# Attention layers alternating with sorted top-two expert mixtures on eight sequences

A Trainium2 kernel in raw Bass, and a series of changes to it. Each change is traced through the code, then its result is given.

The kernel runs four layers on eight sequences in two phases, each an attention layer followed by a layer that ends in a mixture of experts. In a mixture the pool queue scatters token rows into `sorted_u`, the sync queue loads row groups into `XT` and expert weights into `W1`, and the tensor, scalar and vector queues take 46 tiles (two halves of `NTL` = 23) through `hidden`, `outputs` and `evacuate`. The scalar queue's `store` writes each tile from one of six `Yb` slots to `sorted_y`, the pool's `gather` fetches rows into eight `Yg` slots, and the vector queue's `combine` adds them to `X`. In phase 0 the second half's tile loop also starts the next attention layer through `fill`. Counting semaphores such as `y_out`, `y_in`, `mixed`, `evacuated` and `hid_act` order the queues.

## The inputs

The reference program's inputs, by name, type and shape:

~~~text
L0_attn_a_x: float32 [8, 256, 128]
L0_attn_a_Wq: float32 [128, 128]
L0_attn_a_bq: float32 [128]
L0_attn_a_Wk: float32 [128, 128]
L0_attn_a_bk: float32 [128]
L0_attn_a_Wv: float32 [128, 128]
L0_attn_a_bv: float32 [128]
L0_attn_a_Wo: float32 [128, 128]
L0_attn_a_bo: float32 [128]
L0_attn_b_Wq: float32 [128, 128]
L0_attn_b_Wk: float32 [128, 128]
L0_attn_b_Wv: float32 [128, 128]
L0_attn_b_Wo: float32 [128, 128]
L0_ffn_ln1_w: float32 [128]
L0_ffn_ln1_b: float32 [128]
L0_ffn_ln2_w: float32 [128]
L0_ffn_ln2_b: float32 [128]
L0_ffn_w_qkv: float32 [128, 384]
L0_ffn_b_qkv: float32 [384]
L0_ffn_w_o: float32 [128, 128]
L0_ffn_b_o: float32 [128]
L0_ffn_w_gate: float32 [128, 8]
L0_ffn_w1: float32 [8, 128, 512]
L0_ffn_b1: float32 [8, 512]
L0_ffn_w2: float32 [8, 512, 128]
L0_ffn_b2: float32 [8, 128]
~~~

## The kernel

This version passes the check below. Parts that the changes do not touch are left out, as marked.

~~~python
import concourse.bass as bass
from concourse import mybir
from contextlib import ExitStack
F32 = mybir.dt.float32
F32R = mybir.dt.float32r
U32 = mybir.dt.uint32
ALU = mybir.AluOpType
ACT = mybir.ActivationFunctionType
AX = mybir.AxisListType
P = 128
D = 128
NB = 8
T = 256
TT = T // P
NT = NB * TT
H = 16
HD = D // H
SL = 32
HG = P // SL
NG = H // HG
NP = H // 2
SHIFT = 27
E = 8
FF = 512
FC = FF // P
BLK = 512
NBLK = NB * T // BLK
BT = BLK // P
EPS = 1e-5
SCALE = float(HD) ** -0.5
LAYERS = ["rope", "ffn", "cov", "ffn"]
EXP_SCALE = {"rope": SCALE, "ffn": SCALE, "cov": 1.0 / HD}
KB = 3
ROUND = float(1 << 23)
VB = 4
NFOLD = 1
HB = NB // 2
GROUPS = HB * TT * 2
NTL = (GROUPS * P + E * (P - 1)) // P
NAT = 2 * NTL
LEAD = 3
LAG = 4
NXG, NW, NGB, NY, NYG = 2, 7, 5, 6, 8
XG = 4
GROUP = [(half * NTL + i, min(XG, NTL - i)) for half in range(2) for i in range(0, NTL, XG)]
NGRP = len(GROUP)
GROUP_OF = {first: q for q, (first, _) in enumerate(GROUP)}
class Event:
    def __init__(self, sem, per):
        self.sem = sem
        self.per = per if isinstance(per, dict) else {k: per for k in LAYERS}
    def after(self, layer, b, k=None):
        per = self.per.get(LAYERS[layer], 0)
        return sum(NB * self.per.get(LAYERS[l], 0) for l in range(layer)) + b * per + (per if k is None else k)
class BlockEvent:
    def __init__(self, sem, per, n=NBLK):
        self.sem = sem
        self.per = per
        self.n = n
    def after(self, ph, j, k=None):
        return (ph * self.n + j) * self.per + (self.per if k is None else k)
def need(eng, event, layer, b, k=None):
    v = event.after(layer, b, k)
    if v > 0:
        eng.wait_ge(event.sem, v)
class Bank:
    def __init__(self):
        self.free = None
    def take(self, eng):
        if self.free is not None:
            need(eng, *self.free)
    def give(self, event, layer, b, k=None):
        self.free = (event, layer, b, k)
class Ring:
# ... lines 75 to 78 left out
    def take(self, eng, key):
# ... lines 80 to 83 left out
        return i
    def give(self, key, event, layer, b, k=None):
        self.banks[self.place[key]].give(event, layer, b, k)
def build(nc, d, out):
    ctx = ExitStack()
    with ctx:
        def sb(name, shape, dt=F32):
            return ctx.enter_context(nc.sbuf_tensor(name, shape, dt))
# ... lines 92 to 95 left out
        def sem(name):
            return ctx.enter_context(nc.semaphore(name))
        def event(name, per):
            return Event(sem(name), per)
        X = sb("X", [P, NB, TT, D])
# ... lines 101 to 124 left out
        Y = sb("Y", [P, TT, D])
        Z = sb("Z", [P, TT, D])
        Zhl = sb("Zhl", [P, 2, 2, TT, D], F32R)
        ZT = sb("ZT", [P, 2, T], F32R)
        QKV = sb("QKV", [P, 3, TT, D])
# ... lines 130 to 134 left out
        KQ = sb("KQ", [P, 2, KB, NG, T], F32R)
        KT, QT = KQ[:, 0], KQ[:, 1]
        M = sb("M", [P, 2, TT, H])
        MT = sb("MT", [2 * HG, 2, 2, T], F32R)
        Vx = sb("Vx", [P, VB, TT, H, SL])
        Pr = sb("Pr", [P, 2, HG, TT, T])
        G = sb("G", [P, NGB, FC, P])
        OT = sb("OT", [P, 2, T])
# ... lines 143 to 150 left out
        U = sb("U", [P, NB, TT, D])
        UT = sb("UT", [P, T])
        XT = sb("XT", [P, NXG, XG, D])
        XTT = sb("XTT", [P, 2, XG, P])
        Yb = sb("Yb", [P, NY, D])
        Yg = sb("Yg", [P, NYG, D])
        OH = sb("OH", [P, NT, 2, E])
        SH = sb("SH", [P, NT, 2])
# ... lines 159 to 170 left out
        SLOT = sb("SLOT", [P, 2, GROUPS], U32)
        past = sb("past", [P, NTL, E])
        npast = sb("npast", [P, NTL])
        EID = sb("EID", [P, 2, NTL], U32)
        sorted_u = [nc.dram_tensor(f"sorted_u{k}", (NTL * P, D), F32).ap() for k in range(2)]
        sorted_y = [nc.dram_tensor(f"sorted_y{k}", (NTL * P, D), F32).ap() for k in range(2)]
        LG = sb("LG", [P, NB, TT, E])
# ... lines 178 to 183 left out
        WE = sb("WE", [P, NT, E])
        WT = sb("WT", [E, 2, BT, P])
        bankE = ctx.enter_context(nc.psum_tensor("bankE", [P, HG, TT, T], F32))
        bankR = ctx.enter_context(nc.psum_tensor("bankR", [P, 3, 512], F32))
        bankO = ctx.enter_context(nc.psum_tensor("bankO", [P, 512], F32))
# ... lines 189 to 199 left out
        w_cov = sem("w_cov")
        x_in = [sem(f"x_in{k}") for k in range(NXG)]
        w1_in = [sem(f"w1_in{k}") for k in range(NW)]
        y_out = [sem(f"y_out{k}") for k in range(NY)]
# ... lines 204 to 218 left out
        K_READY = {"rope": 3, "ffn": 2, "cov": 4}
        Q_READY = {"rope": 6, "ffn": 4, "cov": 8}
# ... lines 221 to 248 left out
        GAPS = 2 * BT + 1
# ... lines 250 to 252 left out
        sorted_ = BlockEvent(sem("sorted"), 13, 2)
        x_turned = BlockEvent(sem("x_turned"), 1, NGRP)
        x_copied = BlockEvent(sem("x_copied"), 1, NGRP)
        hid = BlockEvent(sem("hid"), 1, NAT)
        hid_act = BlockEvent(sem("hid_act"), FC, NAT)
        expert = BlockEvent(sem("expert"), 1, NAT)
        evacuated = BlockEvent(sem("evacuated"), 1, NAT)
        mixed = BlockEvent(sem("mixed"), 2 * TT, NB)
        weT = BlockEvent(sem("weT"), 1)
# ... lines 262 to 264 left out
        def as32(ap):
            return ap.bitcast(F32)
        def kq(layer, b):
            return (layer * NB + b) % KB
        def act_bank(*key):
            return bankE[:, ring_e.place[key]].rearrange("p k q -> p (k q)")
        def dve_bank(*key):
            return bankR[:, ring_r.place[key]]
        def sequences(ph, s):
            return [(2 * ph + x // NB, x % NB) if 0 <= x < 2 * NB else None for x in range(s - 5, s + 1)]
        STEPS = 2 * NB + 5
        FILL, DRAIN = 3, 2
        def block_of(u):
            return (u[0] // 2, u[1] // 2) if u and LAYERS[u[0]] == "ffn" and u[1] % 2 else None
        def group_at(at):
            return GROUP_OF.get(at + XG + 2) if at % NTL + XG + 2 < NTL else None
        def group_of(at):
            q = max(q for q, (first, _) in enumerate(GROUP) if first <= at)
            return q, at - GROUP[q][0]
        def own_steps(ph):
            return range(FILL if ph else 0, STEPS - DRAIN)
# ... lines 286 to 288 left out
        def _(sp):
# ... lines 290 to 308 left out
            def set_shift(layer, b, half):
                need(sp, mT_copied, layer, b, half + 1)
                for g in range(2):
                    sp.dma_start(QT[SHIFT:P:SL, kq(layer, b), 2 * half + g, :].bitcast(U32),
                                 MT[HG * g:HG * g + HG, b % 2, half, :].bitcast(U32)).then_inc(shifted[half].sem, 16)
            def load_x(ph, q):
                half, i = divmod(GROUP[q][0], NTL)
                n, k = GROUP[q][1], (ph * NGRP + q) % NXG
                if i == 0:
                    sp.wait_ge(scattered[half], 16 * GROUPS * (ph + 1))
                need(sp, x_turned, ph, q - NXG)
                sp.dma_start(XT[:, k, 0:n, :],
                             sorted_u[half][i * P:(i + n) * P, :].rearrange("(j p) d -> p j d", p=P)).then_inc(x_in[k], 16)
            def load_w(ph, at):
                half, i = divmod(at, NTL)
                k = (ph * NAT + at) % NW
                if i == 0:
                    need(sp, sorted_, ph, half)
                e = sp.value_load(EID[0:1, half, i:i + 1], min_val=0, max_val=E - 1)
                need(sp, hid_act, ph, at - NW)
                sp.dma_start(W1[:, k], d["w1b"][bass.ds(e, 1)].rearrange("o p f -> (o p) f")).then_inc(w1_in[k], 16)
            for ph in range(2):
                for s in range(STEPS):
                    u, t, a, m, n, p = sequences(ph, s)
                    if a:
                        set_shift(*a, 1)
                    if m:
                        set_shift(*m, 0)
                for at in range(NW):
                    load_w(ph, at)
                for q in range(2 * NXG):
                    load_x(ph, q)
                for at in range(NAT):
                    if at + NW < NAT:
                        load_w(ph, at + NW)
                    if group_at(at - 1) is not None and group_at(at - 1) % (NGRP // 2) < NGRP // 2 - NXG:
                        load_x(ph, group_at(at - 1) + NXG)
                    if at == NTL - XG - 1:
                        for q in range(NGRP // 2, NGRP // 2 + 2 * NXG):
                            load_x(ph, q)
            dst = out.rearrange("b (t p) d -> p b t d", p=P)
            for b in range(NB):
                need(sp, mixed, 1, b)
                sp.dma_start(dst[:, b], X[:, b]).then_inc(out_done, 16)
            sp.wait_ge(out_done, NB * 16)
        @block.tensor
        def _(pe):
            mm = nc.tensor.matmul
            turn = nc.tensor.transpose
            def head_rows(layer, b, h):
                return slice(SL * (h % HG), SL * (h % HG) + SL), kq(layer, b), h // HG
            def do_scores(layer, b, i):
                if i % 4 == 0:
                    need(pe, shifted[i // 4], layer, b)
                for h in (2 * i, 2 * i + 1):
                    ring_e.take(pe, ("S", layer, b, h))
                    rows, kb, g = head_rows(layer, b, h)
                    for z in range(TT):
                        k = mm(act_bank("S", layer, b, h)[:, z * T:z * T + T], KT[rows, kb, g, z * P:z * P + P],
                               QT[rows, kb, g, :], start=True, stop=True)
                    k.then_inc(scores.sem, 1)
# ... lines 370 to 381 left out
            def do_pv(layer, b, g, kc):
# ... lines 383 to 389 left out
                for j in range(HG):
                    k = mm(bankO[SL * j:SL * j + SL, cols], Vx[:, b % VB, kc, HG * g + j, :],
                           Pr[:, g % 2, j, kc, :], start=(g % 2 == 0 and kc == 0),
                           stop=(g % 2 == 1 and kc == TT - 1))
                if kc == TT - 1:
                    k.then_inc(pv.sem, 1)
# ... lines 396 to 414 left out
            def do_proj(layer, b):
                kind = LAYERS[layer]
                need(pe, zT_copied, layer, b)
                if b == 0 and kind == "ffn":
                    pe.wait_ge(w_ffn, 3)
                if b == 0 and kind == "cov":
                    pe.wait_ge(w_cov, 5)
                for t in range(TT):
# ... lines 423 to 487 left out
            def do_fold():
# ... lines 489 to 492 left out
                ring_r.give(("fold",), folded, 0, 0)
            def step(u, t, a, m, n, p):
                if a:
                    do_scores(*a, 0)
# ... lines 497 to 505 left out
                if a:
                    do_mT(*a, 1)
                if a and LAYERS[a[0]] == "ffn" and a[1] == NB - 1:
                    do_rank(a[0] // 2, 0, 1)
                if t:
# ... lines 511 to 539 left out
                if m:
                    do_raw(*m, 4)
                if n and LAYERS[n[0]] != "rope":
                    do_kT(*n)
                if a:
# ... lines 545 to 566 left out
                if t:
                    do_wo(*t)
                if n and LAYERS[n[0]] == "rope":
                    do_qT(*n)
                if a:
                    do_pv(*a, 2, 1)
            def do_rank(ph, half, part):
                own = OH[:, half * HB * TT:(half + 1) * HB * TT].rearrange("p n k e -> p (n k e)")
                if part == 0:
                    need(pe, gated, ph, 2 * half + 1)
# ... lines 577 to 587 left out
            def turn_x(ph, q):
                x = ph * NGRP + q
                pe.wait_ge(x_in[x % NXG], 16 * (x // NXG + 1))
                ring_e.take(pe, ("x", ph, q))
                for j in range(GROUP[q][1]):
# ... lines 593 to 595 left out
            def hidden(ph, at):
                n = ph * NAT + at
                q, j = group_of(at)
                if j == 0:
                    need(pe, x_copied, ph, q)
                pe.wait_ge(w1_in[n % NW], 16 * (n // NW + 1))
                ring_e.take(pe, ("hid", ph, at))
                for c in range(FC):
                    k = mm(act_bank("hid", ph, at)[:, c * P:c * P + P], W1[:, n % NW, c * P:c * P + P],
                           XTT[:, (ph * NGRP + q) % 2, j, :], start=True, stop=True)
                k.then_inc(hid.sem, 1)
                ring_e.give(("hid", ph, at), hid_act, ph, at)
            def outputs(ph, at):
# ... lines 609 to 618 left out
                k.then_inc(expert.sem, 1)
                ring_r.give(("out", ph, at), evacuated, ph, at)
            def do_weT(ph, j):
                need(pe, gated, ph, j)
# ... lines 623 to 634 left out
            def drain(ph, i):
                layer = 2 * ph + 1
                if i == 1:
                    do_uT(layer, NB - 2)
                if i == 4:
                    do_gate(layer, NB - 2)
                    do_uT(layer, NB - 1)
                if i == 6:
                    do_gate(layer, NB - 1)
                if i == 9:
                    do_rank(ph, 1, 0)
                if i == 10:
                    do_rank(ph, 1, 1)
                if i in (12, 16):
                    do_weT(ph, i // 4 - 1)
                if i in (15, 19):
                    do_b2(ph, (i - 3) // 4 - 1)
            def fill(layer, i):
                if i in (7, 14):
                    do_zT(layer, i // 14)
                if i in (9, 16):
                    do_proj(layer, i // 16)
                if i in (12, 19):
                    do_kT(layer, i // 19)
                if i in (13, 21):
                    do_qT(layer, i // 21)
                if i == 20:
                    do_mT(layer, 0, 0)
                if 16 <= i <= 22:
                    do_raw(layer, 0, i - 16)
            def mixture(ph):
# ... lines 666 to 675 left out
                for half in range(2):
                    turn_x(ph, half * NGRP // 2)
                    turn_x(ph, half * NGRP // 2 + 1)
                    for at in range(half * NTL, half * NTL + LEAD):
                        hidden(ph, at)
                    for at in range(half * NTL, half * NTL + NTL):
                        if at % NTL + LEAD < NTL:
                            hidden(ph, at + LEAD)
                        outputs(ph, at)
                        if group_at(at) is not None:
                            turn_x(ph, group_at(at))
                        drain(ph, at)
                        if ph == 0:
# ... lines 689 to 691 left out
            for ph in range(2):
                for s in own_steps(ph):
                    if ph == 0 and s == 8:
                        pe.wait_ge(in_moe, 4 * 16)
                    if ph == 0 and s == 3:
                        pe.wait_ge(in_rope2, 4 * 16)
                        pe.wait_ge(ready_pool, 5)
                    step(*sequences(ph, s))
                    if s == STEPS - DRAIN - 2:
                        do_rank(ph, 0, 0)
                mixture(ph)
        @block.scalar
        def _(act):
# ... lines 705 to 749 left out
            def do_uT(layer, b):
                if LAYERS[layer] == "ffn":
# ... lines 752 to 755 left out
                    nc.scalar.activation(UT[:], act_bank("uT", layer, b)[:, 0:T], ACT.Identity, bias=lncols[:, 3:4],
                                         scale=lncols[:, 2:3]).then_inc(uT_copied.sem, 1)
            def step(u, t, a, m, n, p):
                if a:
                    do_exp(*a, 0)
                if n:
                    do_zT(*n)
                if a:
                    do_exp(*a, 1)
                    do_mT(*a, 1)
                if t:
                    do_pv(*t, 1)
                if a:
                    do_exp(*a, 2)
                    do_exp(*a, 3)
                    do_exp(*a, 4)
                if u:
                    do_uT(*u)
                if a:
                    do_exp(*a, 5)
                if n and LAYERS[n[0]] != "rope":
                    do_kT(*n)
                if a:
                    do_pv(*a, 0)
                if m:
                    do_mT(*m, 0)
                if a:
                    do_exp(*a, 6)
                if t:
                    do_onT(*t)
                if n:
                    if LAYERS[n[0]] == "rope":
                        do_kT(*n)
                    else:
                        do_qT(*n)
                if a:
                    do_exp(*a, 7)
                if block_of(u) is not None:
                    do_gate_exp(*block_of(u))
                if n and LAYERS[n[0]] == "rope":
                    do_qT(*n)
            def do_gate_exp(ph, j):
# ... lines 798 to 805 left out
            def copy_x(ph, q):
                n = GROUP[q][1]
                need(act, x_turned, ph, q)
                if q >= 2:
                    need(act, hid, ph, sum(GROUP[q - 2]) - 1)
                elif ph:
                    need(act, hid, ph - 1, sum(GROUP[q - 2 + NGRP]) - 1)
                nc.scalar.activation(XTT[:, (ph * NGRP + q) % 2, 0:n, :].rearrange("p j r -> p (j r)"),
                                     act_bank("x", ph, q)[:, 0:n * P], ACT.Identity, bias=lncols[:, 3:4],
                                     scale=lncols[:, 2:3]).then_inc(x_copied.sem, 1)
            def hidden(ph, at):
                n = ph * NAT + at
                need(act, expert, ph, at - NGB)
                need(act, hid, ph, at)
                for c in range(FC):
                    nc.scalar.activation(G[:, n % NGB, c, :], act_bank("hid", ph, at)[:, c * P:c * P + P],
                                         ACT.Gelu_apprx_tanh,
                                         bias=W1[:, n % NW, FF + c:FF + c + 1]).then_inc(hid_act.sem, 1)
            def store(ph, at):
                half, i = divmod(at, NTL)
                k = (ph * NAT + at) % NY
                if ph and i == 0:
                    need(act, mixed, ph - 1, HB * half + HB - 1)
                need(act, evacuated, ph, at)
                act.dma_start(sorted_y[half][i * P:i * P + P, :], Yb[:, k]).then_inc(y_out[k], 16)
            def drain(ph, i):
                layer = 2 * ph + 1
                if i == 1:
                    do_uT(layer, NB - 2)
                if i == 4:
                    do_uT(layer, NB - 1)
                if i == 6:
                    do_gate_exp(ph, 3)
                if i in (12, 16):
                    do_weT(ph, i // 4 - 1)
            def fill(layer, i):
                if i in (7, 14):
                    do_zT(layer, i // 14)
                if i in (12, 19):
                    do_kT(layer, i // 19)
                if i in (13, 21):
                    do_qT(layer, i // 21)
                if i == 20:
                    do_mT(layer, 0, 0)
            def mixture(ph):
                layer = 2 * ph + 1
                do_weT(ph, 0)
                do_pv(layer, NB - 1, 1)
                do_weT(ph, 1)
                do_onT(layer, NB - 1)
                for half in range(2):
                    for x in range(2):
                        copy_x(ph, half * NGRP // 2 + x)
                        hidden(ph, half * NTL + x)
                    for at in range(half * NTL, half * NTL + NTL):
                        if at % NTL + 2 < NTL:
                            hidden(ph, at + 2)
                        if group_at(at) is not None:
                            copy_x(ph, group_at(at))
                        if at >= LAG:
                            store(ph, at - LAG)
                        drain(ph, at)
                        if ph == 0:
                            fill(layer + 1, at - NTL)
                for at in range(NAT - LAG, NAT):
                    store(ph, at)
            for ph in range(2):
                for s in own_steps(ph):
                    step(*sequences(ph, s))
                mixture(ph)
        @block.vector
        def _(dve):
            v = nc.vector
            tt = v.tensor_tensor
            vones = Vx[:].rearrange("p v t (r k j) s -> p (v t r) k j s", r=2, k=2)
            v.memset(Vx[:], 0.0).then_inc(ready_dve, 1)
            dve.wait_ge(in_rope, 3 * 16)
            v.tensor_copy(ident_r[:].rearrange("p (x q) -> p x q", x=2),
                          ident[:].unsqueeze(1).broadcast_to([P, 2, P])).then_inc(w_rope, 1)
            v.tensor_copy(w_hi["rope"][:], w_qkv["rope"][:]).then_inc(w_rope, 1)
            dve.wait_ge(w_rope, 2)
# ... lines 887 to 986 left out
            def centre_w():
# ... lines 988 to 990 left out
                dve.wait_ge(w_cov, 1)
                v.tensor_scalar(wmean[:], wmean[:], 1.0 / HD, None, ALU.mult).then_inc(w_cov, 1)
                dve.wait_ge(w_cov, 2)
                tt(w, w, wmean[:].unsqueeze(2).broadcast_to([P, 2 * H, HD]), ALU.subtract).then_inc(w_cov, 1)
            def late(p):
                return p and p[0] == 2 and p[1] >= HB
            def step(gone, u, t, a, m, n, p, nxt):
                if a:
                    do_max(*a, 7)
                if a and LAYERS[a[0]] == "ffn" and a[1] == NB - 1:
                    sort_rows(a[0] // 2, 0)
                if m:
                    do_max(*m, 0)
                rope = n and LAYERS[n[0]] == "rope"
                if n:
                    do_proj(*n)
                if m:
                    do_max(*m, 1)
                if n:
                    turn(*n, 0)
                if rope:
                    rotate(*n, 1, 0)
                    rotate(*n, 1, 1)
                if m:
                    do_max(*m, 2)
                if n:
                    turn(*n, 1)
                if t:
                    divide(*t)
                if m == (0, 0):
                    do_fold()
                if m:
                    do_max(*m, 3)
                if rope:
                    rotate(*n, 0, 0)
                if m:
                    do_max(*m, 4)
                if rope:
                    rotate(*n, 0, 1)
                if late(p):
                    combine(0, p[1])
                    norm_in(*p)
                if nxt and not late(nxt):
                    norm_in(*nxt)
                if m:
                    do_max(*m, 5)
                if rope:
                    rotate(*n, 2, 0)
                    rotate(*n, 2, 1)
                if u:
                    do_gate(*u)
                if block_of(gone) is not None:
                    weigh(*block_of(gone))
                if block_of(u) is not None:
                    choose(*block_of(u))
                if m:
                    do_max(*m, 6)
                if t:
                    residual(*t)
                    norm3_in(*t)
# ... lines 1051 to 1063 left out
            def weigh(ph, j):
# ... lines 1065 to 1071 left out
                need(dve, gate_exp, ph, j)
                v.tensor_scalar(denom[:], second[:], 1.0, None, ALU.add).then_inc(gated.sem, 1)
                need(dve, gated, ph, j, k)
                tt(OH[:, js, 0, :], io, across(idx[:, :, 0]), ALU.is_equal).then_inc(gated.sem, 1)
# ... lines 1076 to 1090 left out
            def sort_rows(ph, half):
# ... lines 1092 to 1095 left out
                if ph:
                    need(dve, mixed, ph - 1, HB * half + HB - 1)
                v.tensor_scalar(ntiles[:, 0], bank[:, P:P + E], 1.0 / P, (P - 1) / (2.0 * P), ALU.mult,
                                ALU.add).then_inc(sorted_.sem, 1)
# ... lines 1100 to 1111 left out
                done(7)
                tt(rank[:], rank[:], OH[:, half * HB * TT:(half + 1) * HB * TT].rearrange("p n k e -> p (n k) e"),
                   ALU.mult).then_inc(sorted_.sem, 1)
                done(8)
# ... lines 1116 to 1122 left out
                done(12)
                v.tensor_scalar(EID[:, half], npast[:], float(E - 1), None, ALU.min).then_inc(sorted_.sem, 1)
            xt = X[:].rearrange("p b t d -> p (b t) d").rearrange("p (j t) d -> p j t d", j=NBLK)
            def add_b2(ph, j):
# ... lines 1127 to 1130 left out
            def evacuate(ph, at):
                n = ph * NAT + at
                need(dve, expert, ph, at)
                if n >= NY:
                    dve.wait_ge(y_out[n % NY], 16 * (n // NY))
                v.tensor_copy(Yb[:, n % NY], dve_bank("out", ph, at)[:, 0:D]).then_inc(evacuated.sem, 1)
            def combine(ph, b):
                need(dve, b2_added, ph, b // 2)
                for t in range(TT):
                    for k in range(2):
                        n = (ph * NB + b) * 2 * TT + 2 * t + k
                        dve.wait_ge(y_in[n % NYG], 16 * (n // NYG + 1))
                        if k:
                            need(dve, mixed, ph, b, 2 * t + 1)
                        v.scalar_tensor_tensor(X[:, b, t, :], Yg[:, n % NYG], SH[:, b * TT + t, k:k + 1], X[:, b, t, :],
                                               ALU.mult, ALU.add).then_inc(mixed.sem, 1)
            def drain(ph, i):
                layer = 2 * ph + 1
                if i == 4:
                    do_gate(layer, NB - 2)
                if i == 6:
                    do_gate(layer, NB - 1)
                    choose(ph, 3)
                if i == 8:
                    weigh(ph, 3)
                if i == 9:
                    copy_totals(ph, 1)
                if i == 10:
                    sort_rows(ph, 1)
                if i in (15, 19):
                    add_b2(ph, (i - 3) // 4 - 1)
            def fill(layer, i):
                if i == 4:
                    combine(0, 0)
                    norm_in(layer, 0)
                if i == 6:
                    combine(0, 1)
                if i in (9, 16):
                    do_proj(layer, i // 16)
                    turn(layer, i // 16, 0)
                    turn(layer, i // 16, 1)
                if i == 9:
                    norm_in(layer, 1)
                if 16 <= i <= 22:
                    do_max(layer, 0, i - 16)
                if i in (17, 20):
                    combine(0, (i - 11) // 3)
                    norm_in(layer, (i - 11) // 3)
            def mixture(ph):
                layer = 2 * ph + 1
                weigh(ph, 2)
                divide(layer, NB - 1)
                add_b2(ph, 0)
                add_b2(ph, 1)
                residual(layer, NB - 1)
                norm3_in(layer, NB - 1)
                for at in range(NAT):
                    evacuate(ph, at)
                    drain(ph, at)
                    if ph == 0:
                        fill(layer + 1, at - NTL)
                    if ph and at - NTL in (6, 8, 10, 12):
                        combine(ph, (at - NTL) // 2 - 3)
                if ph:
                    for b in range(HB, NB):
                        combine(ph, b)
            for ph in range(2):
                for s in own_steps(ph):
                    if ph == 0 and s == 6:
                        centre_w()
                    if ph == 0 and s == 0:
                        norm_in(0, 0)
                    step(sequences(ph, s - 1)[0], *sequences(ph, s), sequences(ph, s + 1)[5])
                    if s == STEPS - DRAIN - 2:
                        copy_totals(ph, 0)
                mixture(ph)
        @block.gpsimd
        def _(pool):
            g = nc.gpsimd
            g.memset(halves[:], -0.5).then_inc(ready_pool, 1)
            g.memset(Yg[:, 0], 0.0).then_inc(zero_set, 1)
            g.memset(as32(Kst[:]), 0.0).then_inc(ready_pool, 1)
            g.memset(as32(Qst[:]), 0.0).then_inc(ready_pool, 1)
            pool.wait_ge(ready_pool, 2)
            g.memset(as32(Kst[:, :, :, SHIFT:SHIFT + 1]), 1.0).then_inc(ready_pool, 1)
            def moments(ev, layer, b, mv, sm, k):
                g.tensor_scalar(sm[:, 0], mv[:, :, 1], EPS, None, ALU.add).then_inc(ev.sem, 1)
                need(pool, ev, layer, b, k + 1)
                g.tensor_tensor(sm[:, 1], sm[:, 0], halves[:], ALU.pow).then_inc(ev.sem, 1)
                need(pool, ev, layer, b, k + 2)
                g.tensor_scalar(sm[:, 2], sm[:, 1], -1.0, None, ALU.mult).then_inc(ev.sem, 1)
                need(pool, ev, layer, b, k + 3)
                g.tensor_tensor(sm[:, 3], mv[:, :, 0], sm[:, 2], ALU.mult).then_inc(ev.sem, 1)
# ... lines 1224 to 1228 left out
            def norm(layer, b):
                kind, mv, sm, ev = LAYERS[layer], meanvar[:, b % 2], lnsmall, z_ready
                need(pool, ln_stats, layer, b)
                if (layer, b) == (0, 0):
                    pool.wait_ge(ready_pool, 1)
                moments(ev, layer, b, mv, sm, 0)
                normalise(ev, Y if kind == "ffn" else Z, X[:, b], sm)
                k = 6
                if kind == "ffn":
                    g.tensor_tensor(sm[:, 4], mv[:, :, 1], sm[:, 1], ALU.mult).then_inc(ev.sem, 1)
                    need(pool, ev, layer, b, 7)
                    g.tensor_tensor(sm[:, 5], sm[:, 4], sm[:, 1], ALU.mult).then_inc(ev.sem, 1)
                    need(pool, ev, layer, b, 8)
                    g.tensor_scalar(sm[:, 6], sm[:, 5], EPS, None, ALU.add).then_inc(ev.sem, 1)
                    need(pool, ev, layer, b, 9)
                    g.tensor_tensor(sm[:, 7], sm[:, 6], halves[:], ALU.pow).then_inc(ev.sem, 1)
                    need(pool, ev, layer, b, 10)
                    for t in range(TT):
                        g.tensor_scalar(Z[:, t, :], Y[:, t, :], sm[:, 7, t:t + 1], 1.0,
                                        ALU.mult, ALU.mult).then_inc(ev.sem, 1)
                    k = 12
                x = layer * NB + b - 2
                if x >= 0:
                    need(pool, zT, x // NB, x % NB)
                need(pool, ev, layer, b, k)
                g.tensor_copy(Zhl[:, b % 2, 0], Z[:]).then_inc(ev.sem, 1)
                need(pool, ev, layer, b, k + 1)
                g.tensor_tensor(Zhl[:, b % 2, 1], Z[:], as32(Zhl[:, b % 2, 0]), ALU.subtract).then_inc(ev.sem, 1)
                if kind != "cov":
                    if (layer, b) == (0, 0):
                        pool.wait_ge(in_rope2, 4 * 16)
                    src, dst = (Y[:], Hs[:, b]) if kind == "ffn" else (X[:, b], X[:, b])
                    g.tensor_tensor(dst, src, b_o[kind][:].unsqueeze(1).broadcast_to([P, TT, D]),
                                    ALU.add).then_inc(ev.sem, 1)
            STH = TT * H
# ... lines 1264 to 1294 left out
            def stack_q(layer, b):
                kind, ev = LAYERS[layer], stacked
                k = K_READY[kind]
                qv, qs = stacked_from(kind, 0), Qst[:].rearrange("p t h s -> p (t h) s")
                if kind == "rope":
                    rotated(layer, b, 0)
                    k += 1
                    need(pool, ev, layer, b, k)
                need(pool, qT, layer, b, 0)
                g.tensor_copy(qs[:, :, 0:2 * HD].rearrange("p n (r x) -> p n r x", r=2), twice(qv)).then_inc(ev.sem, 1)
                need(pool, ev, layer, b, k + 1)
                g.tensor_tensor(qs[:, :, 2 * HD:3 * HD], qv, as32(qs[:, :, 0:HD]), ALU.subtract).then_inc(ev.sem, 1)
                if kind == "cov":
                    hq = hsq[:, 0:STH].unsqueeze(2)
                    g.tensor_copy(qs[:, :, 24:26], hq.broadcast_to([P, STH, 2])).then_inc(ev.sem, 1)
                    need(pool, ev, layer, b, k + 3)
                    g.tensor_tensor(qs[:, :, 26:27], hq, as32(qs[:, :, 24:25]), ALU.subtract).then_inc(ev.sem, 1)
            def stack_v(layer, b):
                kind, ev = LAYERS[layer], stacked
                vv = (R1[:, 2] if kind == "rope" else QKV[:, 2].rearrange("p t (h x) -> p t h x", x=HD)).rearrange(
                    "p t h x -> p (t h) x")
                if (layer, b) == (0, 0):
                    pool.wait_ge(ready_dve, 3)
                x = layer * NB + b - VB
                if x >= 0:
                    need(pool, pv, x // NB, x % NB)
                if kind == "rope":
                    rotated(layer, b, 2)
                    need(pool, ev, layer, b, 7)
                vx = Vx[:, b % VB].rearrange("p t (r k j) s -> p (t r) k j s", r=2, k=2)
                vs = vv.rearrange("p (t r k j) x -> p (t r) k j x", t=TT, r=2, k=2)
                for k in range(2):
                    at_k = k * (HD + 1)
                    g.tensor_copy(vx[:, :, k, :, at_k:at_k + HD], vs[:, :, k]).then_inc(ev.sem, 1)
# ... lines 1329 to 1341 left out
            def close(layer, b):
                if LAYERS[layer] == "ffn":
                    ev = u_ready
                    need(pool, ln3_stats, layer, b)
                    moments(ev, layer, b, meanvar3[:, b % 2], lnsmall3, 0)
                    if layer == 3:
                        need(pool, uT, 1, b)
                        pool.wait_ge(scattered[b // HB], 16 * GROUPS)
                    normalise(ev, U[:, b], Hs[:, b], lnsmall3)
                    g.tensor_tensor(X[:, b], X[:, b], Hs[:, b], ALU.add).then_inc(ev.sem, 1)
            def scatter(ph, half):
                need(pool, sorted_, ph, half, 10)
                need(pool, u_ready, 2 * ph + 1, HB * half + HB - 1, 6)
                if ph:
                    need(pool, x_turned, ph - 1, (half + 1) * NGRP // 2 - 1)
                else:
                    pool.wait_ge(zeroed, 2 * 16)
                for n in range(GROUPS):
                    b, t = divmod(half * HB * TT + n // 2, TT)
                    g.indirect_dma_start(sorted_u[half][:, :],
                                         bass.IndirectOffsetOnAxis(ap=SLOT[:, half, n:n + 1], axis=0),
                                         U[:, b, t, :], None).then_inc(scattered[half], 16)
            def gather(ph, b):
                half = b // HB
                if b % HB == 0:
                    stored = ph * NAT + NTL * half + NTL
                    for k in range(NY):
                        pool.wait_ge(y_out[k], 16 * len(range(k, stored, NY)))
                for x in range(2 * TT):
                    n = (ph * NB + b) * 2 * TT + x
                    if n >= NYG:
                        pool.wait_ge(mixed.sem, n - NYG + 1)
                    at = (b % HB) * 2 * TT + x
                    g.indirect_dma_start(Yg[:, n % NYG], None, sorted_y[half][:, :],
                                         bass.IndirectOffsetOnAxis(ap=SLOT[:, half, at:at + 1], axis=0)).then_inc(
                        y_in[n % NYG], 16)
            def prepare_ffn():
                pool.wait_ge(in_ffn, 6 * 16)
                g.tensor_copy(lnb1[:], lncols[:, 1:2].broadcast_to([P, P])).then_inc(ready_pool, 1)
            def split_ffn():
                pool.wait_ge(fold, 1)
                g.tensor_scalar(w_qkv["ffn"][:], w_qkv["ffn"][:], lncols[:, 0:1], 1.0, ALU.mult, ALU.mult).then_inc(w_ffn, 1)
                pool.wait_ge(w_ffn, 1)
                g.tensor_copy(w_hi["ffn"][:], w_qkv["ffn"][:]).then_inc(w_ffn, 1)
                pool.wait_ge(w_ffn, 2)
                g.tensor_tensor(w_lo["ffn"][:], w_qkv["ffn"][:], as32(w_hi["ffn"][:]), ALU.subtract).then_inc(w_ffn, 1)
            def split_cov():
                pool.wait_ge(w_cov, 3)
                g.tensor_copy(w_hi["cov"][:], w_qkv["cov"][:]).then_inc(w_cov, 1)
                pool.wait_ge(w_cov, 4)
                g.tensor_tensor(w_lo["cov"][:], w_qkv["cov"][:], as32(w_hi["cov"][:]), ALU.subtract).then_inc(w_cov, 1)
            def clear_cov():
                pool.wait_ge(kT.sem, 3 * NB * 2)
                pool.wait_ge(qT.sem, 3 * NB * 2)
                for st in (Kst, Qst):
                    g.memset(as32(st[:, :, :, 3 * HD:SHIFT]), 0.0).then_inc(ready_pool, 1)
                pool.wait_ge(ready_pool, 8)
            def step(u, t, a, m, n, p):
                early = (t and LAYERS[t[0]] == "rope") or (n and LAYERS[n[0]] == "rope") or (3, 0) in (n, p)
                if early and p:
                    norm(*p)
                if u:
                    close(*u)
                if n:
                    if n == (3, 0):
                        clear_cov()
                    stack_k(*n)
                if t:
                    unrope(*t)
                if n:
                    stack_q(*n)
                    stack_v(*n)
                if p and not early:
                    norm(*p)
                if p and p[0] == 2 and 0 < p[1] < NB - 1:
                    gather(0, p[1] + 1)
            for ph in range(2):
                for s in range(STEPS):
                    if ph == 0 and s == 2:
                        g.tensor_scalar(w_o["rope"][:], w_o["rope"][:], -1.0, None, ALU.mult).then_inc(ready_pool, 1)
                        prepare_ffn()
                    if ph == 0 and s == 5:
                        split_ffn()
                    if ph == 0 and s == 7:
                        split_cov()
                    if ph and s == 0:
                        gather(0, 0)
                        gather(0, 1)
                    step(*sequences(ph, s))
                    if s == STEPS - DRAIN - 1:
                        scatter(ph, 0)
                    if s == STEPS - 1:
                        scatter(ph, 1)
            for b in range(NB):
                gather(1, b)
_OUT = (NB, T, D)
def kernel(**inputs):
    import numpy as np
    import concourse.bacc as bacc
    from concourse.bass_utils import run_bass_kernel_spmd
    i = {k: np.asarray(v) for k, v in inputs.items()}
    def rows(a):
        return np.ascontiguousarray(np.tile(a.reshape(1, -1), (P, 1)))
    theta = (10000.0 ** (-np.arange(0, HD, 2, dtype=np.float32)[None, :] / HD)).astype(np.float32)
    freqs = np.arange(T, dtype=np.float32)[:, None] * theta
    table = np.concatenate([np.cos(freqs), np.sin(freqs)], axis=-1).astype(np.float32)
    cos, sin = table[:, ::2], table[:, 1::2]
    def spread(a):
        a = a.reshape(TT, P, HD).transpose(1, 0, 2)[:, None, :, None, :]
        return np.ascontiguousarray(np.broadcast_to(a, (P, 3, TT, H, HD)))
    a = {
# ... lines 1453 to 1470 left out
        "sortc": np.concatenate([np.triu(np.ones((P, P)), 1),
                                 np.kron(np.triu(np.ones((GROUPS, GROUPS)), 1), np.eye(E)), np.ones((P, P)),
                                 np.tile(np.eye(E), (GROUPS, 1)), rows(np.tril(np.ones((E, E)))),
# ... lines 1474 to 1481 left out
    for name, x in a.items():
        x = np.ascontiguousarray(x)
        arrays[f"in_{name}"] = x
        args[name] = nc.dram_tensor(f"in_{name}", x.shape, mybir.dt.from_np(x.dtype), kind="ExternalInput").ap()
    out = nc.dram_tensor("out_x", _OUT, F32, kind="ExternalOutput").ap()
# ... lines 1487 to 1490 left out
~~~

## The check

Each version is built for the chip and then run in the instruction-level simulator with its race detector on. The run must end, and the outputs must be finite and agree with the reference within bounds. A version can fail by a data race (a PSUM bank conflict among them), a semaphore race, a deadlock, NaN or inf, wrong values, a read of memory that it has not written, or a refusal by the build. The simulator fills memory that was never written with NaN and refuses most reads of bytes that still belong to an earlier tile.

## Change 1, to the kernel above

~~~diff
--- before.py
+++ after.py
@@ -857,12 +857,15 @@
                     for x in range(2):
                         copy_x(ph, half * NGRP // 2 + x)
                         hidden(ph, half * NTL + x)
+                    if half:
+                        for at in range(NTL - LAG, NTL):
+                            store(ph, at)
                     for at in range(half * NTL, half * NTL + NTL):
                         if at % NTL + 2 < NTL:
                             hidden(ph, at + 2)
                         if group_at(at) is not None:
                             copy_x(ph, group_at(at))
-                        if at >= LAG:
+                        if at % NTL >= LAG:
                             store(ph, at - LAG)
                         drain(ph, at)
                         if ph == 0:
@@ -1189,8 +1192,8 @@
                     drain(ph, at)
                     if ph == 0:
                         fill(layer + 1, at - NTL)
-                    if ph and at - NTL in (6, 8, 10, 12):
-                        combine(ph, (at - NTL) // 2 - 3)
+                    if ph and at - NTL in (9, 13, 17, 21):
+                        combine(ph, (at - NTL - 9) // 4)
                 if ph:
                     for b in range(HB, NB):
                         combine(ph, b)
@@ -1361,14 +1364,16 @@
                     g.indirect_dma_start(sorted_u[half][:, :],
                                          bass.IndirectOffsetOnAxis(ap=SLOT[:, half, n:n + 1], axis=0),
                                          U[:, b, t, :], None).then_inc(scattered[half], 16)
-            def gather(ph, b):
+            def gather(ph, b, parts=range(2 * TT)):
                 half = b // HB
-                if b % HB == 0:
+                if b % HB == 0 and 0 in parts:
                     stored = ph * NAT + NTL * half + NTL
                     for k in range(NY):
                         pool.wait_ge(y_out[k], 16 * len(range(k, stored, NY)))
-                for x in range(2 * TT):
+                for x in parts:
                     n = (ph * NB + b) * 2 * TT + x
+                    if ph and half == 0:
+                        need(pool, evacuated, ph, NTL + 2 + b * 2 * TT + x)
                     if n >= NYG:
                         pool.wait_ge(mixed.sem, n - NYG + 1)
                     at = (b % HB) * 2 * TT + x
@@ -1400,21 +1405,28 @@
                 early = (t and LAYERS[t[0]] == "rope") or (n and LAYERS[n[0]] == "rope") or (3, 0) in (n, p)
                 if early and p:
                     norm(*p)
+                fetched = p and p[0] == 2 and 0 < p[1] < NB - 1
                 if u:
                     close(*u)
+                if fetched:
+                    gather(0, p[1] + 1, range(0, 1))
                 if n:
                     if n == (3, 0):
                         clear_cov()
                     stack_k(*n)
+                if fetched:
+                    gather(0, p[1] + 1, range(1, 2))
                 if t:
                     unrope(*t)
                 if n:
                     stack_q(*n)
                     stack_v(*n)
+                if fetched:
+                    gather(0, p[1] + 1, range(2, 3))
                 if p and not early:
                     norm(*p)
-                if p and p[0] == 2 and 0 < p[1] < NB - 1:
-                    gather(0, p[1] + 1)
+                if fetched:
+                    gather(0, p[1] + 1, range(3, 4))
             for ph in range(2):
                 for s in range(STEPS):
                     if ph == 0 and s == 2:
@@ -1426,8 +1438,9 @@
                         split_cov()
                     if ph and s == 0:
                         gather(0, 0)
+                    step(*sequences(ph, s))
+                    if ph and s == 0:
                         gather(0, 1)
-                    step(*sequences(ph, s))
                     if s == STEPS - DRAIN - 1:
                         scatter(ph, 0)
                     if s == STEPS - 1:
~~~

The change stores the first half's last tiles before the second half's loop, spaces phase 1's `combine` calls, paces its first-half gathers by `evacuated`, and splits or moves phase 0's gathers. Two things are to be checked: whether the pool's reordered gathers, `norm` and stack calls form no wait cycle with `combine`, and whether each tile is stored once, keeping `y_out` counts true.

Row `n` of a gather waits for `mixed` at `n - 7`, reached once `combine` has read row `n - 8`. Rows 0 to 7 skip that wait, and `norm(2, 0)` between them follows `combine(0, 0)`, which uses rows 0 to 3. With `p` = (2, b), the parts fetch sequence b+1 and wait for `combine(0, b - 1)`. `norm(2, b)` follows `combine(0, b)`, fetched earlier, and the stack calls handle b-1, whose `do_proj` precedes `combine(0, b + 1)` on the vector queue. In phase 1 a row waits for tile 25+4b+x, at most 28+4b, while `combine(1, b)` follows tile 32+4b. Rows of b = 2 and 3 wait for `combine` of 0 and 1. At b = 3, `gather(0, 4)` awaits every store through tile 45 ahead of `stack_k`; the tile loop's `fill` uses the stacks of sequences 0 and 1 alone, made in earlier steps. Every wait points backwards.

Trips 4 to 22 store tiles 0 to 18, the added loop 19 to 22, trips 27 to 45 tiles 23 to 41, and the closing loop 42 to 45: each once. The added loop needs `evacuated` through tile 22, whose slot needs tile 16, stored in trip 20, and whose `outputs` precedes the second half. The `y_out` counts hold.

Verdict: it passes the check.

Result: the version passed the check.

## Change 2, on top of change 1

~~~diff
--- before.py
+++ after.py
@@ -1421,12 +1421,10 @@
                 if n:
                     stack_q(*n)
                     stack_v(*n)
-                if fetched:
-                    gather(0, p[1] + 1, range(2, 3))
                 if p and not early:
                     norm(*p)
-                if fetched:
-                    gather(0, p[1] + 1, range(3, 4))
+                if p and p[0] == 2 and 0 < p[1] < NB - 1:
+                    gather(0, p[1] + 1)
             for ph in range(2):
                 for s in range(STEPS):
                     if ph == 0 and s == 2:
~~~

In the pool's `step`, the gathers of parts 2 and 3 give way to one `gather(0, p[1] + 1)` with default parts after `norm`, while the calls for parts 0 and 1 stay. Two things are to be checked: whether each `y_in` count that `combine` awaits matches the gathers issued into that slot, and whether no gather writes a `Yg` slot while `combine` may read it.

With `p` = (2, 1), `gather(0, p[1] + 1, range(0, 1))` issues row `n` = 8 into slot 0 and raises `y_in[0]` from 16 to 32; `range(1, 2)` does the same for row 9 and slot 1. The call after `norm` takes the default `range(2 * TT)`, so it fetches rows 8 and 9 again before 10 and 11. `combine(0, 2)` awaits 32 on `y_in[0]`, which the first copy alone supplies. The counts no longer match.

The repeat of row 8 has one wait, `pool.wait_ge(mixed.sem, n - NYG + 1)`, which is 1. That shows `combine(0, 0)` read row 0, after `y_in[0]` reached 16; it says nothing of 32. Both DMAs use column 8 of `SLOT` and write `Yg[:, 0]`, with no completion wait between them: a write-write race. `combine(0, 2)` may also be reading that slot.

A second fault lies further on. `combine(0, 4)` awaits 48 on `y_in[0]` for row 16, and the repeat supplies it, so a chip could add sequence 2's row. That is a later vector step, so the overlapping writes are met first.

Verdict: it fails with a data race.

Result: the version failed with a data race.

~~~text
RaceCondition: Single-core race (core 0)
WRITE(Yg) without proper synchronization with prior op WRITE(Yg) that updates y_in0 to 32, but this WRITE only waited on y_in0 >= 16. Both are SDMA packets (numbered per (queue, engine) ring, over the whole run, in the order their producers registered them): prior is packets on SWDGE queue 0 (qPoolDynamic) engines 0,1,2,3,4,5,6,7,8,9,10,11,12,13,14,15 (#40 on engine 0); current is packets on SWDGE queue 0 (qPoolDynamic) engines 0,1,2,3,4,5,6,7,8,9,10,11,12,13,14,15 (#42 on engine 0): same ring (engine 0), but no packet from #40 up to (not including) #42 carries DMB or WB, and a bit on the late [cut]
[cut]
~~~

## Change 3, on top of change 1

~~~diff
--- before.py
+++ after.py
@@ -1438,9 +1438,8 @@
                         split_cov()
                     if ph and s == 0:
                         gather(0, 0)
+                        gather(0, 1)
                     step(*sequences(ph, s))
-                    if ph and s == 0:
-                        gather(0, 1)
                     if s == STEPS - DRAIN - 1:
                         scatter(ph, 0)
                     if s == STEPS - 1:
~~~

The pool now issues `gather(0, 1)` directly after `gather(0, 0)` and before phase 1's first `step`, instead of after that step. Two things are to be checked: whether the `y_out` waits in `gather(0, 0)` cover every `sorted_y[0]` row that `gather(0, 1)` reads, and whether those gathers wait on nothing that needs `norm(2, 0)`, which now follows them.

`gather(0, 0)` has `stored` = 23 and waits for `y_out[0]` to `y_out[4]` at 64 and `y_out[5]` at 48. Those are four stores for slots 0 to 4 and three for slot 5, tiles 0 to 22 in all, which is every tile of `sorted_y[0]`. A slot has one store in flight, since `evacuate` waits for `16 * (n // NY)` before it refills the slot, so 48 on slot 5 means tiles 5, 11 and 17. `gather(0, 1)` reads the same `sorted_y[0]` later on the same queue, so those waits cover its rows too.

Its rows are `n` = 4 to 7, below `NYG`, so the `mixed` wait is skipped. `ph` is 0, so the `evacuated` wait is skipped, and `1 % HB` is not 0, so it has no `y_out` wait of its own. The waits of `gather(0, 0)` need stores through tile 22, hence evacuations that the vector queue makes before any `fill` at 4. `norm(2, 0)` needs `norm_in(layer, 0)`, issued in that `fill` after `combine(0, 0)`. No gather ahead of `norm(2, 0)` depends on it, and `combine(0, 1)` finds its rows issued.

Verdict: it passes the check.

Result: the version passed the check.
